# A change to a kernel

A Trainium2 kernel in Tile. Each change is traced through the code before it is run; then its result is given, and at the end why.

## The inputs

The reference program's inputs, by name, type and shape:

~~~text
L0_attn_hidden_states: float32 [2, 1024, 512]
L0_attn_Wq: float32 [512, 1024]
L0_attn_Wk: float32 [512, 1024]
L0_attn_Wv: float32 [512, 2048]
L0_attn_Wg: float32 [512, 2048]
L0_attn_Ws: float32 [512, 1024]
L0_attn_Wo: float32 [2048, 512]
L0_attn_g_norm_weight: float32 [128]
L0_ffn_w_router: float32 [2, 512]
L0_ffn_w_fc: float32 [2, 2048, 512]
L0_ffn_w_proj: float32 [2, 512, 2048]
~~~

## The kernel

This version passes the check below.

~~~python
from contextlib import ExitStack
import concourse.bass as bass
import concourse.tile as tile
from concourse.ap import dram_disjoint_views
from concourse import mybir
from concourse.bass import ts
from concourse.masks import make_identity
from concourse._compat import with_exitstack
F32 = mybir.dt.float32
AF = mybir.ActivationFunctionType
ALU = mybir.AluOpType
AX = mybir.AxisListType
P = 128
B, T, D = 2, 1024, 512
NT = B * T // P
NBLK = B * T // 512
DC = D // P
NE, HID = 2, 2048
HQ = 512
NHQ = HID // HQ
H, DK, DV, M = 16, 64, 128, 64
HG = 4
NG = H // HG
NPR = HG // 2
NC = T // P
EPS = 1e-5
PASSES = (4, 4, 4, 2, 2, 1)
NPASS = len(PASSES)
STARTS = [P * sum(PASSES[:j]) for j in range(NPASS)]
NSLOT = P * sum(PASSES)
REGION = NSLOT + P
ROW = D + 4
NOTOK = 1 << 20
GROUPS = (4, 4, 4, 2, 1, 1)
@with_exitstack
def tile_macaron(
    ctx: ExitStack,
    tc: tile.TileContext,
    x_in: bass.AP,
    w_fc: bass.AP,
    w_proj: bass.AP,
    w_router: bass.AP,
    w_q: bass.AP,
    w_ks: bass.AP,
    w_v: bass.AP,
    w_g: bass.AP,
    w_o: bass.AP,
    g_norm: bass.AP,
    out: bass.AP,
):
    nc = tc.nc
    PSUM = bass.MemoryType.PSUM
    const = ctx.enter_context(tc.tile_pool(name="const", bufs=1))
    xpool = ctx.enter_context(tc.tile_pool(name="xres", bufs=1))
    xtp = ctx.enter_context(tc.tile_pool(name="xnT", bufs=NBLK))
    wpool = ctx.enter_context(tc.tile_pool(name="weights", bufs=7))
    work = ctx.enter_context(tc.tile_pool(name="work", bufs=2))
    small = ctx.enter_context(tc.tile_pool(name="small", bufs=3))
    ps2 = ctx.enter_context(tc.tile_pool(name="ps2", bufs=2, space=PSUM))
    ps1 = ctx.enter_context(tc.tile_pool(name="ps1", bufs=1, space=PSUM))
    rows = xpool.tile([P, NT, ROW], F32, tag="x", name="x")
    x = [rows[:, i, 0:D] for i in range(NT)]
    for i in range(NT):
        nc.sync.dma_start(out=x[i], in_=x_in[i])
    ident = const.tile([P, P], F32, tag="ident", name="ident")
    make_identity(nc, ident)
    ones = const.tile([P, P], F32, tag="ones", name="ones")
    nc.gpsimd.memset(ones, 1.0)
    causal = const.tile([P, NPR, P], F32, tag="causal", name="causal")
    for h in range(NPR):
        nc.gpsimd.affine_select(
            out=causal[:, h, :],
            in_=ones,
            pattern=[[1, P]],
            compare_op=ALU.is_ge,
            fill=0.0,
            base=0,
            channel_multiplier=-1,
        )
    eps = const.tile([P, 1], F32, tag="eps", name="eps")
    nc.gpsimd.memset(eps, EPS)
    strict = const.tile([P, P], F32, tag="strict", name="strict")
    nc.gpsimd.tensor_tensor(strict, causal[:, 0, :], ident, ALU.subtract)
    wr = const.tile([P, DC, NE], F32, tag="wr", name="wr")
    nc.sync.dma_start(out=wr.rearrange("p c e -> p (c e)"), in_=w_router)
    wdif = const.tile([P, DC], F32, tag="wdif", name="wdif")
    nc.vector.tensor_tensor(wdif, wr[:, :, 0], wr[:, :, 1], ALU.subtract)
    wd = const.tile([P, D], F32, tag="wd", name="wd")
    wdp = ps1.tile([P, D], F32, tag="st", name="wdp")
    for dc in range(DC):
        dg = small.tile([P, P], F32, tag="dg", name=f"dg{dc}", bufs=2)
        nc.vector.tensor_scalar(dg, ident, wdif[:, dc : dc + 1], None, ALU.mult)
        nc.tensor.matmul(wdp[:, ts(dc, P)], lhsT=ones, rhs=dg, start=True, stop=True)
    nc.scalar.copy(wd, wdp)
    toki = const.tile([P, NT], mybir.dt.int32, tag="toki", name="toki")
    nc.gpsimd.iota(toki, pattern=[[P, NT]], base=0, channel_multiplier=1)
    tokid = const.tile([P, NT], F32, tag="tokid", name="tokid")
    nc.gpsimd.tensor_copy(tokid, toki)
    tili = const.tile([P, NT], mybir.dt.int32, tag="tili", name="tili")
    nc.gpsimd.iota(tili, pattern=[[P, NT]], base=0, channel_multiplier=0)
    tile0 = const.tile([P, NT], F32, tag="tile0", name="tile0")
    nc.gpsimd.tensor_copy(tile0, tili)
    zero16 = const.tile([P, NT], F32, tag="zero16", name="zero16")
    nc.gpsimd.memset(zero16, 0.0)
    caps = const.tile([P, NPASS], F32, tag="caps", name="caps")
    starts = const.tile([P, NPASS], F32, tag="starts", name="starts")
    least = const.tile([P, 5], F32, tag="least", name="least")
    for j in range(NPASS):
        nc.gpsimd.memset(caps[:, j : j + 1], float(PASSES[j]))
        nc.gpsimd.memset(starts[:, j : j + 1], float(STARTS[j] // P))
    for j, v in enumerate((4, 8, 12, 2, 4)):
        nc.gpsimd.memset(least[:, j : j + 1], float(v))
    nc.gpsimd.tensor_copy(
        rows[:, :, ROW - 1 : ROW].bitcast(mybir.dt.int32), toki.unsqueeze(2)
    )
    blank = const.tile([P, ROW], F32, tag="blank", name="blank")
    nc.gpsimd.memset(blank[:, 0 : ROW - 1], 0.0)
    nc.gpsimd.memset(blank[:, ROW - 1 : ROW].bitcast(mybir.dt.int32), NOTOK)
    gn = const.tile([P, 1], F32, tag="gn", name="gn")
    nc.sync.dma_start(out=gn, in_=g_norm)
    gnh = const.tile([P, 1], F32, tag="gnh", name="gnh")
    nc.vector.tensor_scalar(gnh, gn, 0.5, None, ALU.mult)
    sk_st, sv_st = [], []
    for b in range(B):
        sk = const.tile([P, NPR, 2 * M], F32, tag=f"sk{b}", name=f"sk{b}")
        sv = const.tile([P, NPR, 2 * DV], F32, tag=f"sv{b}", name=f"sv{b}")
        nc.gpsimd.memset(sk, 0.0)
        nc.gpsimd.memset(sv, 0.0)
        sk_st.append(sk)
        sv_st.append(sv)
    xs = tc.dram_tile([NE * REGION, ROW], F32, name="xs")
    xs_views = dram_disjoint_views(xs, NT + NE)
    x1 = tc.dram_tile([NT * P, D], F32, name="x1")
    x1_views = dram_disjoint_views(x1, NSLOT // P)
    out_views = dram_disjoint_views(out.rearrange("n p d -> (n p) d"), NSLOT // P)
    def load_w(src, name):
        t = wpool.tile([P, src.shape[1]], F32, tag="w", name=name)
        nc.sync.dma_start(out=t, in_=src)
        return t
    def norm_stats(blk, ph):
        mv = small.tile([P, 4, 2], F32, tag="mv", name=f"mv{ph}_{blk}")
        for j in range(4):
            st = small.tile([P, 6], F32, tag="bnst", name=f"bnst{ph}_{blk}_{j}")
            nc.vector.bn_stats(st, x[blk * 4 + j])
            nc.vector.bn_aggr(mv[:, j, :], st)
        rstd = small.tile([P, 4], F32, tag="rstd", name=f"rstd{ph}_{blk}")
        nc.scalar.activation(rstd, mv[:, :, 1], AF.Sqrt, bias=eps)
        nc.vector.reciprocal(rstd, rstd)
        return mv, rstd
    def layernorm_T(blk, ph):
        mv, rstd = norm_stats(blk, ph)
        xT = xtp.tile([P, DC, 512], F32, tag="xnT", name=f"xnT{ph}_{blk}")
        for j in range(4):
            xn = work.tile([P, D], F32, tag="og", name=f"xn{ph}_{blk}_{j}")
            nc.vector.tensor_scalar(
                xn, x[blk * 4 + j], mv[:, j, 0:1], rstd[:, j : j + 1],
                ALU.subtract, ALU.mult,
            )
            tp = ps1.tile([P, DC, P], F32, tag="tr", name=f"lt{ph}_{blk}_{j}")
            for dc in range(DC):
                nc.tensor.transpose(tp[:, dc, :], xn[:, ts(dc, P)], ident)
            nc.scalar.copy(xT[:, :, ts(j, P)], tp)
        return xT
    A_TAGS = ("kET", "v", "sg", "msk")
    OP_TAGS = ((ps2, "at"), (ps2, "at"), (ps1, "ok"), (ps1, "ov"))
    def small_t(shape, tag, name, dt=F32, bufs=2):
        return small.tile(shape, dt, tag=tag, name=name, bufs=bufs)
    def sort_tokens(ph):
        V = nc.vector
        e1 = small_t([P, NT], "e1", f"e1{ph}")
        run = small_t([P, NT], "run", f"run{ph}")
        before = small_t([P, NT], "bef", f"bef{ph}")
        pos = small_t([P, NT], "pos", f"pos{ph}", mybir.dt.int32)
        i0 = 0
        for n in GROUPS:
            g = slice(i0, i0 + n)
            nm = f"{ph}_{i0}"
            for i in range(i0, i0 + n):
                st = small.tile([P, 6], F32, tag="bnst", name=f"bnst{ph}_{i}")
                nc.vector.bn_stats(st, x[i])
                nc.vector.bn_aggr(rows[:, i, D : D + 2], st)
                prod = work.tile([P, D], F32, tag="oT", name=f"pr{ph}_{i}")
                nc.vector.scalar_tensor_tensor(
                    prod, x[i], rows[:, i, D : D + 1], wd, ALU.subtract, ALU.mult,
                    accum_out=rows[:, i, D + 2 : D + 3],
                )
            V.tensor_scalar(e1[:, g].unsqueeze(2), rows[:, g, D + 2 : D + 3], 0.0, None, ALU.is_lt)
            rstd = rows[:, g, D + 1 : D + 2]
            nc.scalar.activation(rstd, rstd, AF.Sqrt, bias=eps)
            V.reciprocal(rstd, rstd)
            V.tensor_tensor_scan(
                run[:, g], e1[:, g], zero16[:, 0:n],
                run[:, i0 - 1 : i0] if i0 else 0.0, ALU.add, ALU.add,
            )
            V.tensor_tensor(before[:, g], run[:, g], e1[:, g], ALU.subtract)
            rp = ps1.tile([P, NT], F32, tag="st", name=f"rp{nm}")
            nc.tensor.matmul(rp[:, 0:n], lhsT=strict, rhs=e1[:, g], start=True, stop=False)
            nc.tensor.matmul(rp[:, 0:n], lhsT=ones, rhs=before[:, g], start=False, stop=True)
            if i0 + n == NT:
                total = ps1.tile([P, 1], F32, tag="ok", name=f"n1{ph}")
                nc.tensor.matmul(total, lhsT=ones, rhs=run[:, NT - 1 : NT], start=True, stop=True)
            r0 = small_t([P, n], "r0", f"r0{nm}")
            r1 = small_t([P, n], "r1", f"r1{nm}")
            V.tensor_tensor(r0, tokid[:, g], rp[:, 0:n], ALU.subtract)
            V.scalar_tensor_tensor(r1, rp[:, 0:n], float(REGION), r0, ALU.add, ALU.subtract)
            V.tensor_tensor(r1, r1, e1[:, g], ALU.mult)
            V.tensor_tensor(pos[:, g], r0, r1, ALU.add)
            for i in range(i0, i0 + n):
                nc.gpsimd.indirect_dma_start(
                    out=xs_views[i][:, :],
                    out_offset=bass.IndirectOffsetOnAxis(ap=pos[:, i : i + 1], axis=0),
                    in_=rows[:, i, :],
                    in_offset=None,
                )
            i0 += n
        n1 = small_t([P, 1], "n1", f"n1s{ph}")
        V.tensor_copy(n1, total)
        tab = small_t([P, 2 + 2 * NPASS], "tab", f"tab{ph}", mybir.dt.int32)
        V.tensor_scalar(tab[:, 0:1], n1, -1.0, float(NT * P), ALU.mult, ALU.add)
        V.tensor_scalar(tab[:, 1:2], n1, float(REGION), None, ALU.add)
        k0 = small_t([P, 1], "k0", f"k0{ph}")
        lt = small_t([P, NT], "lt", f"lt{ph}")
        V.tensor_scalar(lt, tile0, n1, float(NT * P), ALU.add, ALU.is_lt)
        V.tensor_reduce(k0, lt, AX.X, ALU.add)
        tk = small_t([P, NPASS], "tk", f"tk{ph}")
        q = small_t([P, 1], "q", f"q{ph}")
        V.tensor_scalar(tk[:, 0:3], least[:, 0:3], k0, None, ALU.is_le)
        V.tensor_reduce(q, tk[:, 0:3], AX.X, ALU.add)
        V.scalar_tensor_tensor(k0, q, -4.0, k0, ALU.mult, ALU.add)
        V.tensor_scalar(tk[:, 3:5], least[:, 3:5], k0, None, ALU.is_le)
        V.tensor_reduce(q, tk[:, 3:5], AX.X, ALU.add)
        V.scalar_tensor_tensor(tk[:, 5:6], q, -2.0, k0, ALU.mult, ALU.add)
        V.tensor_scalar(tab[:, 2 : 2 + NPASS], tk, -1.0, 1.0, ALU.mult, ALU.add)
        own = small_t([P, NPASS], "own", f"own{ph}")
        f0 = small_t([P, NPASS], "f0", f"f0{ph}")
        f1 = small_t([P, NPASS], "f1", f"f1{ph}")
        V.tensor_tensor(f1, tk, caps, ALU.mult)
        V.tensor_tensor_scan(own, f1, zero16[:, 0:NPASS], 0.0, ALU.add, ALU.add)
        V.tensor_tensor(f0, own, f1, ALU.subtract)
        V.tensor_tensor(f1, starts, f0, ALU.subtract)
        V.tensor_scalar(f1, f1, float(REGION // P), None, ALU.add)
        V.tensor_tensor(f0, f0, f1, ALU.subtract)
        V.tensor_tensor(f0, f0, tk, ALU.mult)
        V.tensor_tensor(f0, f0, f1, ALU.add)
        V.tensor_scalar(tab[:, 2 + NPASS :], f0, float(P), None, ALU.mult)
        ld = nc.sync.value_load
        for e in range(NE):
            end = ld(tab[0:1, e : e + 1], min_val=e * REGION, max_val=e * REGION + NT * P)
            for t in range(1 + e):
                nc.sync.dma_start(
                    out=xs_views[NT + e][bass.ds(end + t * P, P), :], in_=blank
                )
        first = [
            ld(tab[0:1, 2 + NPASS + j : 3 + NPASS + j], min_val=0, max_val=NE * REGION - PASSES[j] * P)
            for j in range(NPASS)
        ]
        ex = [ld(tab[0:1, 2 + j : 3 + j], min_val=0, max_val=1) for j in range(NPASS)]
        return first, ex
    def ffn(ph, views):
        first, ex = sort_tokens(ph)
        def load_tokens(ps):
            n = PASSES[ps]
            raw = xtp.tile([P, n, ROW], F32, tag="xnT", name=f"xs{ph}_{ps}")
            nc.sync.dma_start(
                out=raw, in_=xs[bass.ds(first[ps], n * P), :].rearrange("(j p) f -> p j f", p=P)
            )
            return raw
        def transpose_tokens(ps, raw):
            n = PASSES[ps]
            mw = small_t([P, n], "mw", f"mw{ph}_{ps}")
            d = small_t([P, n], "d", f"d{ph}_{ps}")
            nc.vector.tensor_tensor(
                d.unsqueeze(2), raw[:, :, D + 1 : D + 2], raw[:, :, D + 2 : D + 3], ALU.mult
            )
            nc.vector.scalar_tensor_tensor(mw, d, -1.0, d, ALU.mult, ALU.min)
            nc.scalar.activation(mw, mw, AF.Exp)
            nc.vector.tensor_scalar(mw, mw, 2.0, 2.0, ALU.mult, ALU.add)
            nc.vector.reciprocal(mw, mw)
            xT = xtp.tile([P, DC, n * P], F32, tag="xnT", name=f"xsT{ph}_{ps}")
            for j in range(n):
                xn = work.tile([P, D], F32, tag="og", name=f"xn{ph}_{ps}_{j}")
                nc.vector.tensor_scalar(
                    xn, raw[:, j, 0:D], raw[:, j, D : D + 1], raw[:, j, D + 1 : D + 2],
                    ALU.subtract, ALU.mult,
                )
                tp = ps1.tile([P, DC, P], F32, tag="tr", name=f"lt{ph}_{ps}_{j}")
                for dc in range(DC):
                    nc.tensor.transpose(tp[:, dc, :], xn[:, ts(dc, P)], ident)
                nc.scalar.copy(xT[:, :, ts(j, P)], tp)
            return xT, mw
        def load_expert(src, e, ck, name):
            t = wpool.tile([P, src.shape[2]], F32, tag="w", name=name)
            nc.sync.dma_start(
                out=t, in_=src[bass.ds(e * NHQ + ck, 1), :, :].rearrange("o p f -> p (o f)")
            )
            return t
        def hidden(ps, ck, xT, wfc):
            n = PASSES[ps] * P
            a = []
            for hc in range(HQ // P):
                nm = f"{ph}_{ps}_{ck}_{hc}"
                hp = ps2.tile([P, n], F32, tag="pj", name=f"hp{nm}")
                for dc in range(DC):
                    nc.tensor.matmul(
                        hp,
                        lhsT=wfc[:, dc * HQ + hc * P : dc * HQ + (hc + 1) * P],
                        rhs=xT[:, dc, :],
                        start=(dc == 0), stop=(dc == DC - 1),
                    )
                r = work.tile([P, n], F32, tag="th", name=f"r{nm}")
                nc.scalar.activation(r, hp, AF.Relu, scale=0.5)
                t = work.tile([P, n], F32, tag="sq", name=f"t{nm}")
                nc.vector.scalar_tensor_tensor(t, hp, 0.5, r, ALU.mult, ALU.add)
                at = work.tile([P, n], F32, tag=A_TAGS[hc], name=f"a{nm}", bufs=3)
                nc.scalar.activation(at, t, AF.Square)
                a.append(at)
            return a
        def project(ps, ck, a, wp, ops, raw, mw):
            for j in range(PASSES[ps]):
                if ck == 0:
                    pool, tag = OP_TAGS[j]
                    ops.append(pool.tile([P, D], F32, tag=tag, name=f"op{ph}_{ps}_{j}"))
                for hc in range(HQ // P):
                    nc.tensor.matmul(
                        ops[j], lhsT=a[hc][:, ts(j, P)], rhs=wp[:, ts(hc, D)],
                        start=(ck == 0 and hc == 0), stop=(ck == NHQ - 1 and hc == HQ // P - 1),
                    )
                if ck == NHQ - 1:
                    y = raw[:, j, 0:D]
                    nc.vector.scalar_tensor_tensor(
                        y, ops[j], mw[:, j : j + 1], y, ALU.mult, ALU.add
                    )
                    tok = raw[:, j, ROW - 1 : ROW].bitcast(mybir.dt.int32)
                    nc.gpsimd.indirect_dma_start(
                        out=views[STARTS[ps] // P + j],
                        out_offset=bass.IndirectOffsetOnAxis(ap=tok, axis=0),
                        in_=y,
                        in_offset=None,
                        bounds_check=NT * P - 1,
                        oob_is_err=False,
                    )
        raw = load_tokens(0)
        xT, mw = transpose_tokens(0, raw)
        pending = None
        for ps in range(NPASS):
            ops = []
            for ck in range(NHQ):
                wfc = load_expert(w_fc, ex[ps], ck, f"wfc{ph}_{ps}_{ck}")
                wp = load_expert(w_proj, ex[ps], ck, f"wp{ph}_{ps}_{ck}")
                if ck == 1 and ps + 1 < NPASS:
                    raw_next = load_tokens(ps + 1)
                a = hidden(ps, ck, xT, wfc)
                if ck == NHQ - 1 and ps + 1 < NPASS:
                    xT_next, mw_next = transpose_tokens(ps + 1, raw_next)
                if pending is not None:
                    project(*pending)
                pending = (ps, ck, a, wp, ops, raw, mw)
            raw, xT, mw = raw_next, xT_next, mw_next
        project(*pending)
    class Unit:
        pass
    def attention(ph):
        xT = []
        for blk in range(NBLK):
            for j in range(4):
                i = blk * 4 + j
                dma = nc.scalar if blk == 0 else nc.gpsimd
                dma.dma_start(out=x[i], in_=x1[ts(i, P), :])
            xT.append(layernorm_T(blk, ph))
        weights = {}
        def group_weights(g):
            if g not in weights:
                wq = wpool.tile([P, DC * HG * DK], F32, tag="wq", name=f"wq{g}", bufs=2)
                nc.sync.dma_start(out=wq, in_=w_q[g])
                weights[g] = (
                    load_w(w_ks[g], f"wks{g}"), wq, load_w(w_v[g], f"wv{g}"),
                    load_w(w_g[g], f"wg{g}"), load_w(w_o[g], f"wo{g}"),
                )
            return weights[g]
        def project_tokens(u, w, name):
            pj = ps2.tile([P, 512], F32, tag="pj", name=f"{name}{u.nm}")
            for dc in range(DC):
                nc.tensor.matmul(
                    pj, lhsT=xT[u.blk][:, dc, ts(u.c % 4, P)], rhs=w[:, ts(dc, 512)],
                    start=(dc == 0), stop=(dc == DC - 1),
                )
            return pj
        def keys_slots(u):
            pj = project_tokens(u, u.wks, "pks")
            u.k = work.tile([P, HG * DK], F32, tag="k", name=f"k{u.nm}")
            nc.scalar.copy(u.k, pj[:, 0 : HG * DK])
            u.E = work.tile([P, HG * M], F32, tag="E", name=f"E{u.nm}", bufs=3)
            nc.vector.tensor_scalar(u.E, pj[:, HG * DK :], -32.0, 32.0, ALU.max, ALU.min)
            nc.scalar.activation(u.E, u.E, AF.Exp)
        def values(u):
            pj = project_tokens(u, u.wv, "pv")
            u.v = work.tile([P, HG * DV], F32, tag="v", name=f"v{u.nm}", bufs=3)
            nc.scalar.copy(u.v, pj)
        def gates(u):
            pj = project_tokens(u, u.wg, "pg")
            th = work.tile([P, HG * DV], F32, tag="th", name=f"th{u.nm}")
            nc.scalar.activation(th, pj, AF.Tanh, scale=0.5)
            u.sg = work.tile([P, HG * DV], F32, tag="sg", name=f"sg{u.nm}", bufs=3)
            nc.vector.scalar_tensor_tensor(u.sg, th, 1.0, pj, ALU.add, ALU.mult)
        def queries(u, prev):
            if u.c % 4:
                u.qT = prev.qT
                return
            u.qT = work.tile([P, NPR, 512], F32, tag="qT", name=f"qT{u.nm}")
            for pr in range(NPR):
                pj = ps2.tile([P, 512], F32, tag="pj", name=f"pq{u.nm}_{pr}")
                for dc in range(DC):
                    c0 = dc * HG * DK + pr * P
                    nc.tensor.matmul(
                        pj, lhsT=u.wq[:, c0 : c0 + P], rhs=xT[u.blk][:, dc, :],
                        start=(dc == 0), stop=(dc == DC - 1),
                    )
                nc.scalar.mul(u.qT[:, pr, :], pj, DK ** -0.5)
        def transpose_keys_slots(u):
            tp = ps1.tile([P, 2 * NPR, P], F32, tag="tr", name=f"tk{u.nm}")
            for pr in range(NPR):
                nc.tensor.transpose(tp[:, pr, :], u.k[:, ts(pr, P)], ident)
                nc.tensor.transpose(tp[:, NPR + pr, :], u.E[:, ts(pr, P)], ident)
            u.kET = work.tile([P, 2 * NPR, P], F32, tag="kET", name=f"kET{u.nm}", bufs=3)
            nc.scalar.copy(u.kET, tp)
        def masked_products(u, name, lT, rT):
            m = work.tile([P, HG, P], F32, tag="msk", name=f"{name}{u.nm}", bufs=3)
            for j in range(2):
                r = slice(j * 64, (j + 1) * 64)
                pp = ps2.tile([P, NPR, P], F32, tag="at", name=f"{name}p{u.nm}_{j}")
                for pr in range(NPR):
                    nc.tensor.matmul(
                        pp[:, pr, :], lhsT=lT[r, pr, :], rhs=rT[r, pr, :],
                        start=True, stop=True,
                    )
                nc.vector.tensor_tensor(m[:, ts(j, NPR), :], pp, causal[:, 0:NPR, :], ALU.mult)
            return m
        def scores(u):
            u.A = masked_products(
                u, "A", u.kET[:, 0:NPR, :], u.qT[:, :, ts(u.c % 4, P)]
            )
        def running_sum(u, prev):
            if u.c == 1:
                u.acc = prev.E
            elif u.c > 1:
                u.acc = work.tile([P, HG * M], F32, tag="acc", name=f"acc{u.nm}")
                nc.gpsimd.tensor_tensor(u.acc, prev.acc, prev.E, ALU.add)
            cp = ps1.tile([P, HG * M], F32, tag="st", name=f"cp{u.nm}")
            nc.tensor.matmul(cp, lhsT=causal[:, 0, :], rhs=u.E, start=True, stop=(u.c == 0))
            if u.c:
                nc.tensor.matmul(cp, lhsT=ones, rhs=u.acc, start=False, stop=True)
            u.rC = work.tile([P, HG, M], F32, tag="rC", name=f"rC{u.nm}")
            nc.vector.reciprocal(u.rC, cp.rearrange("p (h m) -> p h m", h=HG))
        def slot_scores(u):
            op = ps1.tile([P, HG, M], F32, tag="ok", name=f"ok{u.nm}")
            for pr in range(NPR):
                if u.c:
                    nc.tensor.matmul(
                        op[:, 2 * pr : 2 * pr + 2, :].rearrange("p h m -> p (h m)"),
                        lhsT=u.qT[:, pr, ts(u.c % 4, P)], rhs=sk_st[u.b][:, pr, :],
                        start=True, stop=False,
                    )
                for h in (2 * pr, 2 * pr + 1):
                    nc.tensor.matmul(
                        op[:, h, :], lhsT=u.A[:, h % 2 * NPR + pr, :], rhs=u.E[:, ts(h, M)],
                        start=(u.c == 0), stop=(u.c == 0 or h % 2 == 1),
                    )
            s = work.tile([P, HG, M], F32, tag="e", name=f"e{u.nm}")
            nc.vector.tensor_tensor(s, op, u.rC, ALU.mult)
            mx = small.tile([P, HG, 1], F32, tag="mx", name=f"mx{u.nm}")
            nc.vector.tensor_reduce(mx, s, AX.X, ALU.max)
            nc.vector.tensor_tensor(s, s, mx.to_broadcast([P, HG, M]), ALU.subtract)
            nc.scalar.activation(s, s, AF.Exp)
            u.rs = small.tile([P, HG, 1], F32, tag="rs", name=f"rs{u.nm}")
            nc.vector.tensor_reduce(u.rs, s, AX.X, ALU.add)
            nc.vector.reciprocal(u.rs, u.rs)
            nc.vector.tensor_tensor(s, s, u.rC, ALU.mult)
            u.u = s
        def update_key_state(u):
            if u.c == NC - 1:
                return
            sp = ps1.tile([P, NPR, 2 * M], F32, tag="st", name=f"skp{u.nm}")
            for pr in range(NPR):
                nc.tensor.matmul(
                    sp[:, pr, :], lhsT=u.k[:, ts(pr, P)], rhs=u.E[:, ts(pr, P)],
                    start=True, stop=True,
                )
            for j in range(2):
                r, m = slice(j * DK, (j + 1) * DK), ts(j, M)
                st = sk_st[u.b][r, :, m]
                if u.c == 0:
                    nc.vector.tensor_copy(st, sp[r, :, m])
                else:
                    nc.vector.tensor_tensor(st, sp[r, :, m], st, ALU.add)
        def transpose_u(u):
            tp = ps1.tile([P, NPR, P], F32, tag="tr", name=f"tu{u.nm}")
            for pr in range(NPR):
                nc.tensor.transpose(
                    tp[:, pr, :], u.u[:, 2 * pr : 2 * pr + 2, :].rearrange("p h m -> p (h m)"), ident
                )
            u.uT = work.tile([P, NPR, P], F32, tag="uT", name=f"uT{u.nm}")
            nc.scalar.copy(u.uT, tp)
        def slot_weights(u):
            u.Bm = masked_products(u, "B", u.kET[:, NPR:, :], u.uT)
        def outputs(u):
            op = ps1.tile([P, HG, DV], F32, tag="ov", name=f"ov{u.nm}")
            for pr in range(NPR):
                if u.c:
                    nc.tensor.matmul(
                        op[:, 2 * pr : 2 * pr + 2, :].rearrange("p h v -> p (h v)"),
                        lhsT=u.uT[:, pr, :], rhs=sv_st[u.b][:, pr, :],
                        start=True, stop=False,
                    )
                for h in (2 * pr, 2 * pr + 1):
                    nc.tensor.matmul(
                        op[:, h, :], lhsT=u.Bm[:, h % 2 * NPR + pr, :], rhs=u.v[:, ts(h, DV)],
                        start=(u.c == 0), stop=(u.c == 0 or h % 2 == 1),
                    )
            sq = work.tile([P, HG, DV], F32, tag="sq", name=f"sq{u.nm}")
            nc.scalar.activation(sq, op, AF.Square)
            ms = small.tile([P, HG, 1], F32, tag="ms", name=f"ms{u.nm}")
            nc.vector.tensor_reduce(ms, sq, AX.X, ALU.add)
            nc.vector.tensor_tensor(ms, ms, u.rs, ALU.mult)
            nc.vector.tensor_tensor(ms, ms, u.rs, ALU.mult)
            nc.scalar.activation(ms, ms, AF.Sqrt, bias=eps, scale=1.0 / DV)
            nc.vector.reciprocal(ms, ms)
            nc.vector.tensor_tensor(ms, ms, u.rs, ALU.mult)
            sg = u.sg.rearrange("p (h v) -> p h v", h=HG)
            nc.gpsimd.tensor_tensor(sg, sg, ms.to_broadcast([P, HG, DV]), ALU.mult)
            u.og = work.tile([P, HG, DV], F32, tag="og", name=f"og{u.nm}")
            nc.vector.tensor_tensor(u.og, op, sg, ALU.mult)
        def update_value_state(u):
            if u.c == NC - 1:
                return
            sp = ps1.tile([P, NPR, 2 * DV], F32, tag="st", name=f"svp{u.nm}")
            for pr in range(NPR):
                nc.tensor.matmul(
                    sp[:, pr, :], lhsT=u.E[:, ts(pr, P)], rhs=u.v[:, ts(pr, 2 * DV)],
                    start=True, stop=True,
                )
            for j in range(2):
                r, v = slice(j * M, (j + 1) * M), ts(j, DV)
                st = sv_st[u.b][r, :, v]
                if u.c == 0:
                    nc.vector.tensor_copy(st, sp[r, :, v])
                else:
                    nc.vector.tensor_tensor(st, sp[r, :, v], st, ALU.add)
        def transpose_out(u):
            tp = ps1.tile([P, HG, P], F32, tag="tr", name=f"to{u.nm}")
            for h in range(HG):
                nc.tensor.transpose(tp[:, h, :], u.og[:, h, :], ident)
            u.oT = work.tile([P, HG, P], F32, tag="oT", name=f"oT{u.nm}")
            nc.scalar.activation(u.oT, tp, AF.Copy, scale=gnh)
        def project_out(u):
            pj = ps2.tile([P, D], F32, tag="pj", name=f"po{u.nm}")
            for h in range(HG):
                nc.tensor.matmul(
                    pj, lhsT=u.oT[:, h, :], rhs=u.wo[:, ts(h, D)],
                    start=(h == 0), stop=(h == HG - 1),
                )
            nc.vector.tensor_tensor(x[u.i], pj, x[u.i], ALU.add)
        units = []
        for g in range(NG):
            for b in range(B):
                for c in range(NC):
                    u = Unit()
                    u.g, u.b, u.c = g, b, c
                    u.i = b * NC + c
                    u.blk = u.i // 4
                    u.nm = f"_{g}_{u.i}"
                    units.append(u)
        n = len(units)
        for i in range(n + 2):
            cur = units[i] if i < n else None
            mid = units[i - 1] if 1 <= i <= n else None
            old = units[i - 2] if i >= 2 else None
            if mid:
                slot_scores(mid)
            if cur:
                cur.wks, cur.wq, cur.wv, cur.wg, cur.wo = group_weights(cur.g)
                keys_slots(cur)
            if old:
                transpose_out(old)
            if cur:
                values(cur)
            if old:
                project_out(old)
            if mid:
                transpose_u(mid)
                update_key_state(mid)
            if cur:
                gates(cur)
                transpose_keys_slots(cur)
                queries(cur, mid)
            if mid:
                slot_weights(mid)
            if cur:
                running_sum(cur, mid)
                scores(cur)
            if mid:
                outputs(mid)
                update_value_state(mid)
    ffn(0, x1_views)
    attention(1)
    ffn(2, out_views)
def kernel(**inputs):
    import numpy as np
    import concourse.bacc as bacc
    from concourse.bass_utils import run_bass_kernel_spmd
    a = {k.removeprefix("L0_"): np.asarray(v) for k, v in inputs.items()}
    def columns(w, per):
        return w.reshape(DC, P, -1, per).transpose(2, 1, 0, 3)
    fc = a["ffn_w_fc"].reshape(NE, NHQ, HQ, DC, P).transpose(0, 1, 4, 3, 2)
    proj = a["ffn_w_proj"].reshape(NE, D, NHQ, HQ // P, P).transpose(0, 2, 4, 3, 1)
    ks = np.concatenate(
        [columns(a["attn_Wk"], HG * DK), columns(a["attn_Ws"], HG * M)], axis=3
    )
    laid = {
        "x": a["attn_hidden_states"].reshape(NT, P, D),
        "w_fc": fc.reshape(NE * NHQ, P, DC * HQ),
        "w_proj": proj.reshape(NE * NHQ, P, HQ // P * D),
        "w_router": a["ffn_w_router"].reshape(NE, DC, P).transpose(2, 1, 0).reshape(P, DC * NE),
        "w_q": columns(a["attn_Wq"], HG * DK).reshape(NG, P, -1),
        "w_ks": ks.reshape(NG, P, -1),
        "w_v": columns(a["attn_Wv"], HG * DV).reshape(NG, P, -1),
        "w_g": columns(a["attn_Wg"], HG * DV).reshape(NG, P, -1),
        "w_o": a["attn_Wo"].reshape(NG, HG, DV, D).transpose(0, 2, 1, 3).reshape(NG, P, -1),
        "g_norm": a["attn_g_norm_weight"].reshape(P, 1),
    }
    nc = bacc.Bacc("TRN2", target_bir_lowering=False, num_devices=1)
    arrays, args = {}, []
    for name, v in laid.items():
        v = np.ascontiguousarray(v)
        arrays[f"in_{name}_dram"] = v
        args.append(
            nc.dram_tensor(f"in_{name}_dram", v.shape, mybir.dt.from_np(v.dtype), kind="ExternalInput").ap()
        )
    args.append(nc.dram_tensor("out_0_dram", (NT, P, D), F32, kind="ExternalOutput").ap())
    with tile.TileContext(nc) as tc:
        tile_macaron(tc, *args)
    r = run_bass_kernel_spmd(nc, [arrays], core_ids=[0])
    return r.results[0]["out_0_dram"].reshape(B, T, D)
~~~

## The check

Each version is built for the chip and then run in the instruction-level simulator with its race detector on. The run must end, and the outputs must be finite and agree with the reference within bounds. A version can fail by a data race, a semaphore race, a deadlock, NaN or inf, wrong values, a read of memory that it has not written, or a refusal by the build. The simulator fills memory that was never written with NaN and refuses most reads of bytes that still belong to an earlier tile. Tile gives a tile its slot at its first write; tiles of one tag take their slots in the order in which the code first writes them, while other ready work may be reordered; a deadlock over slots is found when the kernel is built. The race detector takes semaphore waits and drains, with what follows from them, as order. Queue order serves between TensorE's matmuls and transposes, except in the row-tile case below; on another engine it does not order a compute instruction's write after an earlier compute instruction's read, whatever the distance. It also counts as data races, when nothing orders them, two engines on one PSUM bank and 32-partition quadrant, reads included; two matmuls from different row tiles of one tiling mode into one bank and quadrant; and two Pool instructions in which different Q7 cores both read or both write the same 16 partitions, the cores being counted from each operand's start partition. A wait on an engine's compute instruction covers its earlier compute instructions. Most reads of SBUF or PSUM bytes last written under another tensor's name are refused, padding included.

## Change 1, to the kernel above

~~~diff
--- before.py
+++ after.py
@@ -24,14 +24,13 @@
 NPR = HG // 2
 NC = T // P
 EPS = 1e-5
-PASSES = (4, 4, 4, 2, 2, 1)
-NPASS = len(PASSES)
-STARTS = [P * sum(PASSES[:j]) for j in range(NPASS)]
-NSLOT = P * sum(PASSES)
+NSLOT = 17 * P
 REGION = NSLOT + P
 ROW = D + 4
 NOTOK = 1 << 20
-GROUPS = (4, 4, 4, 2, 1, 1)
+FIRST = ((2, 4, 4, 4, 2, 1), (4, 4, 4, 2, 2), 1)
+LAST = ((4, 4, 4, 2, 2, 1), (4, 4, 4, 2, 1, 1), 2)
+NPASS = 6
 @with_exitstack
 def tile_macaron(
     ctx: ExitStack,
@@ -60,8 +59,13 @@
     ps1 = ctx.enter_context(tc.tile_pool(name="ps1", bufs=1, space=PSUM))
     rows = xpool.tile([P, NT, ROW], F32, tag="x", name="x")
     x = [rows[:, i, 0:D] for i in range(NT)]
+    wrow = wpool.tile([P, P, DC, NE], F32, tag="wq", name="wrow", bufs=2)
+    nc.scalar.dma_start(
+        out=wrow.rearrange("p q c e -> p (q c e)"),
+        in_=w_router.rearrange("q f -> (q f)").unsqueeze(0).to_broadcast([P, P * DC * NE]),
+    )
     for i in range(NT):
-        nc.sync.dma_start(out=x[i], in_=x_in[i])
+        (nc.scalar if 0 < i < 4 else nc.sync).dma_start(out=x[i], in_=x_in[i])
     ident = const.tile([P, P], F32, tag="ident", name="ident")
     make_identity(nc, ident)
     ones = const.tile([P, P], F32, tag="ones", name="ones")
@@ -81,17 +85,12 @@
     nc.gpsimd.memset(eps, EPS)
     strict = const.tile([P, P], F32, tag="strict", name="strict")
     nc.gpsimd.tensor_tensor(strict, causal[:, 0, :], ident, ALU.subtract)
-    wr = const.tile([P, DC, NE], F32, tag="wr", name="wr")
-    nc.sync.dma_start(out=wr.rearrange("p c e -> p (c e)"), in_=w_router)
-    wdif = const.tile([P, DC], F32, tag="wdif", name="wdif")
-    nc.vector.tensor_tensor(wdif, wr[:, :, 0], wr[:, :, 1], ALU.subtract)
-    wd = const.tile([P, D], F32, tag="wd", name="wd")
-    wdp = ps1.tile([P, D], F32, tag="st", name="wdp")
-    for dc in range(DC):
-        dg = small.tile([P, P], F32, tag="dg", name=f"dg{dc}", bufs=2)
-        nc.vector.tensor_scalar(dg, ident, wdif[:, dc : dc + 1], None, ALU.mult)
-        nc.tensor.matmul(wdp[:, ts(dc, P)], lhsT=ones, rhs=dg, start=True, stop=True)
-    nc.scalar.copy(wd, wdp)
+    wd = const.tile([P, DC, P], F32, tag="wd", name="wd")
+    nc.vector.tensor_tensor(
+        wd, wrow[:, :, :, 0].rearrange("p q c -> p c q"),
+        wrow[:, :, :, 1].rearrange("p q c -> p c q"), ALU.subtract,
+    )
+    wd = wd.rearrange("p c q -> p (c q)")
     toki = const.tile([P, NT], mybir.dt.int32, tag="toki", name="toki")
     nc.gpsimd.iota(toki, pattern=[[P, NT]], base=0, channel_multiplier=1)
     tokid = const.tile([P, NT], F32, tag="tokid", name="tokid")
@@ -102,14 +101,6 @@
     nc.gpsimd.tensor_copy(tile0, tili)
     zero16 = const.tile([P, NT], F32, tag="zero16", name="zero16")
     nc.gpsimd.memset(zero16, 0.0)
-    caps = const.tile([P, NPASS], F32, tag="caps", name="caps")
-    starts = const.tile([P, NPASS], F32, tag="starts", name="starts")
-    least = const.tile([P, 5], F32, tag="least", name="least")
-    for j in range(NPASS):
-        nc.gpsimd.memset(caps[:, j : j + 1], float(PASSES[j]))
-        nc.gpsimd.memset(starts[:, j : j + 1], float(STARTS[j] // P))
-    for j, v in enumerate((4, 8, 12, 2, 4)):
-        nc.gpsimd.memset(least[:, j : j + 1], float(v))
     nc.gpsimd.tensor_copy(
         rows[:, :, ROW - 1 : ROW].bitcast(mybir.dt.int32), toki.unsqueeze(2)
     )
@@ -137,26 +128,21 @@
         t = wpool.tile([P, src.shape[1]], F32, tag="w", name=name)
         nc.sync.dma_start(out=t, in_=src)
         return t
-    def norm_stats(blk, ph):
-        mv = small.tile([P, 4, 2], F32, tag="mv", name=f"mv{ph}_{blk}")
-        for j in range(4):
-            st = small.tile([P, 6], F32, tag="bnst", name=f"bnst{ph}_{blk}_{j}")
-            nc.vector.bn_stats(st, x[blk * 4 + j])
-            nc.vector.bn_aggr(mv[:, j, :], st)
-        rstd = small.tile([P, 4], F32, tag="rstd", name=f"rstd{ph}_{blk}")
-        nc.scalar.activation(rstd, mv[:, :, 1], AF.Sqrt, bias=eps)
-        nc.vector.reciprocal(rstd, rstd)
-        return mv, rstd
     def layernorm_T(blk, ph):
-        mv, rstd = norm_stats(blk, ph)
         xT = xtp.tile([P, DC, 512], F32, tag="xnT", name=f"xnT{ph}_{blk}")
         for j in range(4):
-            xn = work.tile([P, D], F32, tag="og", name=f"xn{ph}_{blk}_{j}")
-            nc.vector.tensor_scalar(
-                xn, x[blk * 4 + j], mv[:, j, 0:1], rstd[:, j : j + 1],
-                ALU.subtract, ALU.mult,
-            )
-            tp = ps1.tile([P, DC, P], F32, tag="tr", name=f"lt{ph}_{blk}_{j}")
+            nm = f"{ph}_{blk}_{j}"
+            i = blk * 4 + j
+            st = small.tile([P, 6], F32, tag="bnst", name=f"bnst{nm}")
+            nc.vector.bn_stats(st, x[i])
+            mv = small.tile([P, 2], F32, tag="mv", name=f"mv{nm}")
+            nc.vector.bn_aggr(mv, st)
+            rstd = small.tile([P, 1], F32, tag="rstd", name=f"rstd{nm}")
+            nc.scalar.activation(rstd, mv[:, 1:2], AF.Sqrt, bias=eps)
+            nc.vector.reciprocal(rstd, rstd)
+            xn = work.tile([P, D], F32, tag="og", name=f"xn{nm}")
+            nc.vector.tensor_scalar(xn, x[i], mv[:, 0:1], rstd, ALU.subtract, ALU.mult)
+            tp = ps1.tile([P, DC, P], F32, tag="tr", name=f"lt{nm}")
             for dc in range(DC):
                 nc.tensor.transpose(tp[:, dc, :], xn[:, ts(dc, P)], ident)
             nc.scalar.copy(xT[:, :, ts(j, P)], tp)
@@ -165,29 +151,48 @@
     OP_TAGS = ((ps2, "at"), (ps2, "at"), (ps1, "ok"), (ps1, "ov"))
     def small_t(shape, tag, name, dt=F32, bufs=2):
         return small.tile(shape, dt, tag=tag, name=name, bufs=bufs)
-    def sort_tokens(ph):
-        V = nc.vector
-        e1 = small_t([P, NT], "e1", f"e1{ph}")
-        run = small_t([P, NT], "run", f"run{ph}")
-        before = small_t([P, NT], "bef", f"bef{ph}")
-        pos = small_t([P, NT], "pos", f"pos{ph}", mybir.dt.int32)
-        i0 = 0
-        for n in GROUPS:
+    def load_expert(src, e, ck, name):
+        t = wpool.tile([P, src.shape[2]], F32, tag="w", name=name)
+        nc.sync.dma_start(
+            out=t, in_=src[bass.ds(e * NHQ + ck, 1), :, :].rearrange("o p f -> p (o f)")
+        )
+        return t
+    class Mixture:
+        def __init__(self, ph, plan):
+            self.ph = ph
+            self.passes, self.groups, self.lead = plan
+            self.starts = [sum(self.passes[:j]) for j in range(NPASS)]
+            self.e1 = small_t([P, NT], "e1", f"e1{ph}")
+            self.run = small_t([P, NT], "run", f"run{ph}")
+            self.before = small_t([P, NT], "bef", f"bef{ph}")
+            self.pos = small_t([P, NT], "pos", f"pos{ph}", mybir.dt.int32)
+            self.own = small_t([P, NPASS], "own", f"own{ph}")
+            self.seen = self.ranked = self.done = 0
+        def feed(self):
+            V, i = nc.vector, self.seen
+            nm = f"{self.ph}_{i}"
+            st = small.tile([P, 6], F32, tag="bnst", name=f"bnst{nm}")
+            V.bn_stats(st, x[i])
+            V.bn_aggr(rows[:, i, D : D + 2], st)
+            prod = work.tile([P, D], F32, tag="prod", name=f"pr{nm}", bufs=1)
+            V.scalar_tensor_tensor(
+                prod, x[i], rows[:, i, D : D + 1], wd, ALU.subtract, ALU.mult,
+                accum_out=rows[:, i, D + 2 : D + 3],
+            )
+            self.seen += 1
+            if self.seen == self.ranked + self.groups[self.done]:
+                self.rank(self.groups[self.done])
+                self.done += 1
+                if self.done == self.lead:
+                    self.lead_pass()
+                elif self.done == len(self.groups):
+                    self.rest()
+        def rank(self, n):
+            V, ph, e1, run, before = nc.vector, self.ph, self.e1, self.run, self.before
+            i0 = self.ranked
             g = slice(i0, i0 + n)
             nm = f"{ph}_{i0}"
-            for i in range(i0, i0 + n):
-                st = small.tile([P, 6], F32, tag="bnst", name=f"bnst{ph}_{i}")
-                nc.vector.bn_stats(st, x[i])
-                nc.vector.bn_aggr(rows[:, i, D : D + 2], st)
-                prod = work.tile([P, D], F32, tag="oT", name=f"pr{ph}_{i}")
-                nc.vector.scalar_tensor_tensor(
-                    prod, x[i], rows[:, i, D : D + 1], wd, ALU.subtract, ALU.mult,
-                    accum_out=rows[:, i, D + 2 : D + 3],
-                )
             V.tensor_scalar(e1[:, g].unsqueeze(2), rows[:, g, D + 2 : D + 3], 0.0, None, ALU.is_lt)
-            rstd = rows[:, g, D + 1 : D + 2]
-            nc.scalar.activation(rstd, rstd, AF.Sqrt, bias=eps)
-            V.reciprocal(rstd, rstd)
             V.tensor_tensor_scan(
                 run[:, g], e1[:, g], zero16[:, 0:n],
                 run[:, i0 - 1 : i0] if i0 else 0.0, ALU.add, ALU.add,
@@ -196,75 +201,99 @@
             rp = ps1.tile([P, NT], F32, tag="st", name=f"rp{nm}")
             nc.tensor.matmul(rp[:, 0:n], lhsT=strict, rhs=e1[:, g], start=True, stop=False)
             nc.tensor.matmul(rp[:, 0:n], lhsT=ones, rhs=before[:, g], start=False, stop=True)
-            if i0 + n == NT:
-                total = ps1.tile([P, 1], F32, tag="ok", name=f"n1{ph}")
-                nc.tensor.matmul(total, lhsT=ones, rhs=run[:, NT - 1 : NT], start=True, stop=True)
             r0 = small_t([P, n], "r0", f"r0{nm}")
             r1 = small_t([P, n], "r1", f"r1{nm}")
             V.tensor_tensor(r0, tokid[:, g], rp[:, 0:n], ALU.subtract)
             V.scalar_tensor_tensor(r1, rp[:, 0:n], float(REGION), r0, ALU.add, ALU.subtract)
             V.tensor_tensor(r1, r1, e1[:, g], ALU.mult)
-            V.tensor_tensor(pos[:, g], r0, r1, ALU.add)
+            V.tensor_tensor(self.pos[:, g], r0, r1, ALU.add)
+            rstd = rows[:, g, D + 1 : D + 2]
+            nc.scalar.activation(rstd, rstd, AF.Sqrt, bias=eps)
+            V.reciprocal(rstd, rstd)
             for i in range(i0, i0 + n):
                 nc.gpsimd.indirect_dma_start(
                     out=xs_views[i][:, :],
-                    out_offset=bass.IndirectOffsetOnAxis(ap=pos[:, i : i + 1], axis=0),
+                    out_offset=bass.IndirectOffsetOnAxis(ap=self.pos[:, i : i + 1], axis=0),
                     in_=rows[:, i, :],
                     in_offset=None,
                 )
-            i0 += n
-        n1 = small_t([P, 1], "n1", f"n1s{ph}")
-        V.tensor_copy(n1, total)
-        tab = small_t([P, 2 + 2 * NPASS], "tab", f"tab{ph}", mybir.dt.int32)
-        V.tensor_scalar(tab[:, 0:1], n1, -1.0, float(NT * P), ALU.mult, ALU.add)
-        V.tensor_scalar(tab[:, 1:2], n1, float(REGION), None, ALU.add)
-        k0 = small_t([P, 1], "k0", f"k0{ph}")
-        lt = small_t([P, NT], "lt", f"lt{ph}")
-        V.tensor_scalar(lt, tile0, n1, float(NT * P), ALU.add, ALU.is_lt)
-        V.tensor_reduce(k0, lt, AX.X, ALU.add)
-        tk = small_t([P, NPASS], "tk", f"tk{ph}")
-        q = small_t([P, 1], "q", f"q{ph}")
-        V.tensor_scalar(tk[:, 0:3], least[:, 0:3], k0, None, ALU.is_le)
-        V.tensor_reduce(q, tk[:, 0:3], AX.X, ALU.add)
-        V.scalar_tensor_tensor(k0, q, -4.0, k0, ALU.mult, ALU.add)
-        V.tensor_scalar(tk[:, 3:5], least[:, 3:5], k0, None, ALU.is_le)
-        V.tensor_reduce(q, tk[:, 3:5], AX.X, ALU.add)
-        V.scalar_tensor_tensor(tk[:, 5:6], q, -2.0, k0, ALU.mult, ALU.add)
-        V.tensor_scalar(tab[:, 2 : 2 + NPASS], tk, -1.0, 1.0, ALU.mult, ALU.add)
-        own = small_t([P, NPASS], "own", f"own{ph}")
-        f0 = small_t([P, NPASS], "f0", f"f0{ph}")
-        f1 = small_t([P, NPASS], "f1", f"f1{ph}")
-        V.tensor_tensor(f1, tk, caps, ALU.mult)
-        V.tensor_tensor_scan(own, f1, zero16[:, 0:NPASS], 0.0, ALU.add, ALU.add)
-        V.tensor_tensor(f0, own, f1, ALU.subtract)
-        V.tensor_tensor(f1, starts, f0, ALU.subtract)
-        V.tensor_scalar(f1, f1, float(REGION // P), None, ALU.add)
-        V.tensor_tensor(f0, f0, f1, ALU.subtract)
-        V.tensor_tensor(f0, f0, tk, ALU.mult)
-        V.tensor_tensor(f0, f0, f1, ALU.add)
-        V.tensor_scalar(tab[:, 2 + NPASS :], f0, float(P), None, ALU.mult)
-        ld = nc.sync.value_load
-        for e in range(NE):
-            end = ld(tab[0:1, e : e + 1], min_val=e * REGION, max_val=e * REGION + NT * P)
-            for t in range(1 + e):
-                nc.sync.dma_start(
-                    out=xs_views[NT + e][bass.ds(end + t * P, P), :], in_=blank
-                )
-        first = [
-            ld(tab[0:1, 2 + NPASS + j : 3 + NPASS + j], min_val=0, max_val=NE * REGION - PASSES[j] * P)
-            for j in range(NPASS)
-        ]
-        ex = [ld(tab[0:1, 2 + j : 3 + j], min_val=0, max_val=1) for j in range(NPASS)]
-        return first, ex
-    def ffn(ph, views):
-        first, ex = sort_tokens(ph)
-        def load_tokens(ps):
-            n = PASSES[ps]
-            raw = xtp.tile([P, n, ROW], F32, tag="xnT", name=f"xs{ph}_{ps}")
+            self.ranked += n
+        def count(self, name):
+            total = ps1.tile([P, 1], F32, tag="ok", name=f"{name}p{self.ph}")
+            n = self.ranked
+            nc.tensor.matmul(total, lhsT=ones, rhs=self.run[:, n - 1 : n], start=True, stop=True)
+            return total
+        def lead_pass(self):
+            V, ph, own = nc.vector, self.ph, self.own
+            half = self.passes[0] * P
+            total = self.count("nl")
+            tab = small_t([P, 2], "ltab", f"ltab{ph}", mybir.dt.int32)
+            V.tensor_scalar(own[:, 0:1], total, float(half), None, ALU.is_lt)
+            V.tensor_scalar(tab[:, 0:1], total, float(half), None, ALU.is_ge)
+            V.tensor_scalar(tab[:, 1:2], total, float(half), float(REGION), ALU.is_ge, ALU.mult)
+            ld = nc.sync.value_load
+            self.ex = [ld(tab[0:1, 0:1], min_val=0, max_val=1)]
+            self.first = [ld(tab[0:1, 1:2], min_val=0, max_val=REGION)]
+            self.wfc0 = load_expert(w_fc, self.ex[0], 0, f"wfc{ph}_0_0")
+            self.raw0 = self.load_tokens(0)
+        def load_tokens(self, ps):
+            n = self.passes[ps]
+            raw = xtp.tile([P, n, ROW], F32, tag="xnT", name=f"xs{self.ph}_{ps}")
             nc.sync.dma_start(
-                out=raw, in_=xs[bass.ds(first[ps], n * P), :].rearrange("(j p) f -> p j f", p=P)
+                out=raw,
+                in_=xs[bass.ds(self.first[ps], n * P), :].rearrange("(j p) f -> p j f", p=P),
             )
             return raw
+        def rest(self):
+            V, ph, own = nc.vector, self.ph, self.own
+            n1 = small_t([P, 1], "n1", f"n1s{ph}")
+            V.tensor_copy(n1, self.count("n1"))
+            tab = small_t([P, 2 + 2 * NPASS], "tab", f"tab{ph}", mybir.dt.int32)
+            V.tensor_scalar(tab[:, 0:1], n1, -1.0, float(NT * P), ALU.mult, ALU.add)
+            V.tensor_scalar(tab[:, 1:2], n1, float(REGION), None, ALU.add)
+            k = small_t([P, 1], "k", f"k{ph}")
+            lt = small_t([P, NT], "lt", f"lt{ph}")
+            V.tensor_scalar(lt, tile0, n1, float(NT * P), ALU.add, ALU.is_lt)
+            V.tensor_reduce(k, lt, AX.X, ALU.add)
+            for j, cap in enumerate(self.passes):
+                if j:
+                    V.tensor_scalar(own[:, j : j + 1], k, float(cap), None, ALU.is_ge)
+                if j < NPASS - 1:
+                    V.scalar_tensor_tensor(k, own[:, j : j + 1], -float(cap), k, ALU.mult, ALU.add)
+            f0 = small_t([P, 1], "f0", f"f0{ph}")
+            f1 = small_t([P, 1], "f1", f"f1{ph}")
+            f = small_t([P, NPASS], "f", f"f{ph}")
+            V.tensor_scalar(f0, own[:, 0:1], float(self.passes[0] * P), None, ALU.mult)
+            for j in range(1, NPASS):
+                start = float(self.starts[j] * P + REGION)
+                V.tensor_scalar(f1, f0, -1.0, start, ALU.mult, ALU.add)
+                V.scalar_tensor_tensor(f[:, j : j + 1], f0, 2.0, own[:, j : j + 1], ALU.mult, ALU.mult)
+                V.scalar_tensor_tensor(
+                    f[:, j : j + 1], own[:, j : j + 1], -start, f[:, j : j + 1], ALU.mult, ALU.add
+                )
+                V.tensor_tensor(f[:, j : j + 1], f[:, j : j + 1], f1, ALU.add)
+                if j < NPASS - 1:
+                    V.scalar_tensor_tensor(
+                        f0, own[:, j : j + 1], float(self.passes[j] * P), f0, ALU.mult, ALU.add
+                    )
+            V.tensor_scalar(tab[:, 2 : 2 + NPASS], own, -1.0, 1.0, ALU.mult, ALU.add)
+            V.tensor_copy(tab[:, 3 + NPASS :], f[:, 1:])
+            ld = nc.sync.value_load
+            for e in range(NE):
+                end = ld(tab[0:1, e : e + 1], min_val=e * REGION, max_val=e * REGION + NT * P)
+                for t in range(1 + e):
+                    nc.sync.dma_start(
+                        out=xs_views[NT + e][bass.ds(end + t * P, P), :], in_=blank
+                    )
+            for j in range(1, NPASS):
+                self.first.append(ld(
+                    tab[0:1, 2 + NPASS + j : 3 + NPASS + j],
+                    min_val=0, max_val=NE * REGION - self.passes[j] * P,
+                ))
+                self.ex.append(ld(tab[0:1, 2 + j : 3 + j], min_val=0, max_val=1))
+    def ffn(m, views, feed_rest):
+        ph, PASSES = m.ph, m.passes
+        first, ex = m.first, m.ex
         def transpose_tokens(ps, raw):
             n = PASSES[ps]
             mw = small_t([P, n], "mw", f"mw{ph}_{ps}")
@@ -288,12 +317,6 @@
                     nc.tensor.transpose(tp[:, dc, :], xn[:, ts(dc, P)], ident)
                 nc.scalar.copy(xT[:, :, ts(j, P)], tp)
             return xT, mw
-        def load_expert(src, e, ck, name):
-            t = wpool.tile([P, src.shape[2]], F32, tag="w", name=name)
-            nc.sync.dma_start(
-                out=t, in_=src[bass.ds(e * NHQ + ck, 1), :, :].rearrange("o p f -> p (o f)")
-            )
-            return t
         def hidden(ps, ck, xT, wfc):
             n = PASSES[ps] * P
             a = []
@@ -332,23 +355,27 @@
                     )
                     tok = raw[:, j, ROW - 1 : ROW].bitcast(mybir.dt.int32)
                     nc.gpsimd.indirect_dma_start(
-                        out=views[STARTS[ps] // P + j],
+                        out=views[m.starts[ps] + j],
                         out_offset=bass.IndirectOffsetOnAxis(ap=tok, axis=0),
                         in_=y,
                         in_offset=None,
                         bounds_check=NT * P - 1,
                         oob_is_err=False,
                     )
-        raw = load_tokens(0)
-        xT, mw = transpose_tokens(0, raw)
         pending = None
         for ps in range(NPASS):
             ops = []
             for ck in range(NHQ):
-                wfc = load_expert(w_fc, ex[ps], ck, f"wfc{ph}_{ps}_{ck}")
+                if ps == 0 and ck == 0:
+                    wfc, raw = m.wfc0, m.raw0
+                    xT, mw = transpose_tokens(0, raw)
+                    while feed_rest and m.seen < NT:
+                        m.feed()
+                else:
+                    wfc = load_expert(w_fc, ex[ps], ck, f"wfc{ph}_{ps}_{ck}")
                 wp = load_expert(w_proj, ex[ps], ck, f"wp{ph}_{ps}_{ck}")
                 if ck == 1 and ps + 1 < NPASS:
-                    raw_next = load_tokens(ps + 1)
+                    raw_next = m.load_tokens(ps + 1)
                 a = hidden(ps, ck, xT, wfc)
                 if ck == NHQ - 1 and ps + 1 < NPASS:
                     xT_next, mw_next = transpose_tokens(ps + 1, raw_next)
@@ -359,12 +386,12 @@
         project(*pending)
     class Unit:
         pass
-    def attention(ph):
+    def attention(ph, then):
         xT = []
         for blk in range(NBLK):
             for j in range(4):
                 i = blk * 4 + j
-                dma = nc.scalar if blk == 0 else nc.gpsimd
+                dma = nc.scalar if blk == 0 else nc.sync
                 dma.dma_start(out=x[i], in_=x1[ts(i, P), :])
             xT.append(layernorm_T(blk, ph))
         weights = {}
@@ -559,6 +586,8 @@
                     start=(h == 0), stop=(h == HG - 1),
                 )
             nc.vector.tensor_tensor(x[u.i], pj, x[u.i], ALU.add)
+            if u.g == NG - 1:
+                then.feed()
         units = []
         for g in range(NG):
             for b in range(B):
@@ -600,9 +629,13 @@
             if mid:
                 outputs(mid)
                 update_value_state(mid)
-    ffn(0, x1_views)
-    attention(1)
-    ffn(2, out_views)
+    first_mixture = Mixture(0, FIRST)
+    last_mixture = Mixture(2, LAST)
+    for i in range(FIRST[1][0]):
+        first_mixture.feed()
+    ffn(first_mixture, x1_views, True)
+    attention(1, last_mixture)
+    ffn(last_mixture, out_views, False)
 def kernel(**inputs):
     import numpy as np
     import concourse.bacc as bacc
~~~

### Trace

**Step 1, the hunks.**
- Constants: PASSES, STARTS and GROUPS become FIRST and LAST, each with six passes, groups and a lead index; NSLOT stays 17·P.
- `wrow` takes tag "wq"; x loads 1 to 3 move to the scalar queue.
- `wd` comes from a subtraction of views of `wrow`; `wdp`, `dg`, `wr` and `wdif` go.
- `caps`, `starts` and `least` go.
- `layernorm_T` computes statistics per tile.
- `Mixture` replaces `sort_tokens`: `feed`, `rank`, `count` (bank "ok"), `lead_pass`, `rest`; new tags "prod", "ltab", "k" and "f".
- `ffn` takes `m`, its pass 0 uses `wfc0` and `raw0`, and the feeds of tiles 4 to 15 sit inside it.
- Attention loads blocks 1 to 3 on sync; `project_out` calls `then.feed()` when `u.g == NG - 1`.

**Step 2, wd.** The source is `w_router` [128, 8], flattened to 1024 contiguous elements and repeated with step 0 over 128 partitions; a DMA source may repeat. The tile is 128·4·2·4 = 4096 B, and wq is 4·4·64·4 = 4096 B, so the tag does not grow. The result is wd[p, c, q] = w[q,c,0] − w[q,c,1]. The old product placed wdif[q,c] at column c·128+q with the same sign. Layout and values agree. Both SBUF inputs start at partition 0, so the quadrant warning on two-input Vector instructions is not met.

**Step 3, space.** The added tag "prod" is 2048 B. In bytes per partition, padded to 32:
- const before: 13408; now minus 64 (wr, wdif) and 96, giving 13248.
- rows: 16·516·4 = 33024. xnT: 4·8256 = 33024.
- weights: 7·8192 + 2·4096 = 65536.
- work before: og, oT, th, sq 16384; kET, v, sg, msk 24576; k 2048; E 3072; qT 8192; acc, rC, e, uT 8192; in all 62464. Now 64512.
- small before: about 3072; minus dg 1024, tk and q 128, plus ltab 64 and f 64, giving 2048.

The sum is 211392. The Trainium skill's SBUF page gives about 208 KiB usable. It fits by about 1,400 B. PSUM tags are unchanged: pj and at at two each, tr, st, ok and ov at one each, eight banks.

**Step 4, does the lead pass choose an expert with enough rows?** FIRST: lead is 1, `ranked` is 4, 512 tokens, half = 256. A total of 255 sets own to 1, and expert 0 has 257 rows for the 256 read. A total of 256 gives ex = 1, first = 2304, and expert 1 has exactly 256. LAST: lead is 2, 1024 tokens, half = 512, by the same argument. Every row read has been scattered by groups already ranked. `count` uses `run[:, n - 1 : n]` with n already raised by `self.ranked += n`, so column 3 or 7, which is written. Upper bounds 1 and REGION hold.

**Step 5, the greedy table.** k = ceil(n0/128). FIRST with own0 = 1: k−2 lies in 0..14, to be made from 4,4,4,2,1. For k−2 = 14 the picks are 4,4,4,2,0; for 3 they are 2,1. With own0 = 0, n1 ≥ 256 gives k ≤ 14, also representable. LAST: with own0 = 1, k−4 ≤ 12 from 4,4,2,2,1; 12 = 4+4+2+2 and 11 = 4+4+2+1. With own0 = 0, k ≤ 12. All end at zero remainder.

Expert 1 gets 17 − k0 tiles. Where both counts are multiples of 128 this is k1 + 1, reaching n1+128; otherwise k1. Two blank tiles at REGION+n1 cover both. Expert 0 needs at most 127 blank rows and gets 128.

**Step 6, the first-row formula.** For own = 1: 2·f0 − start + start − f0 = f0. For own = 0: f1 = REGION + starts·128 − f0. Trip j = 1 of FIRST with own0 = 0: f0 = 0, f1 = 2304 + 256, just behind the lead rows. Trip j = 5 ends at most at REGION + 17·128, within 2·REGION. f[:, 0] and tab[:, 8] are never written; are they read? `V.tensor_copy(tab[:, 3 + NPASS :], f[:, 1:])` moves five columns and the loads start at j = 1. Neither is read. All six own columns are written before the `tab[:, 2 : 2 + NPASS]` line.

**Step 7, DRAM order on xs.** New: `load_tokens(0)` reads xs before views 4 to 15 and the blanks are written. Scatters 0 to 3 precede it as tracked writes. Later scatters write xs views after a tracked read. Their rows are disjoint in fact too: in the region of the lead pass's expert they begin at its running count, at least the rows the lead pass reads, and the other expert's rows lie in the other region. Between phases, a phase-2 scatter may hit rows that a phase-0 blank or another view's scatter wrote. The phase-0 loads of passes 1 to 5 read xs after all of those, and the phase-2 scatters follow those reads. The chain stands.

Are all 516 columns written before a scatter? x, D and D+1 by `bn_aggr`, D+2 by `accum_out`, the last by iota's copy; rstd is moved in `rank` but still stands ahead of the scatter loop. They are.

**Step 8, feeds inside attention.** `project_out(old)` with g = 3 runs for i = 0..15 in order, after the final add to x[i], and `seen` follows i. Groups sum to 16 in both plans, so `self.groups[self.done]` never runs past its end. `x[u.i]` is not added to afterwards.

**Step 9, slots and cycles.** Phase-2 `raw0` is the fifth xnT tile while attention holds four. It is written at i = 7; xT[0] is last used by unit i = 3 of group 3, already traced. It can be freed with no dependence on `raw0`. `wfc0` takes a "w" slot: group 3 holds four of seven and group 2's are finished, so no later attention weight queues behind it. Bank "ok": the `slot_scores(mid)` tile is read by its multiply before `count` writes, and `count` is consumed before the next one. Bank "st": the previous `svp` has been read by the state update; `rp` is read by r0 and r1 before `update_key_state`. In ffn 0 the `n1` count takes "ok" before `project` first opens ops[2]; FIRST pass 0 has only two tiles. On sync, the lead's value loads wait for Vector work that depends on x loads placed ahead of them. No cycle is visible.

**Step 10, names.** `first = m.first` and `ex = m.ex` are the same lists that `rest` appends to, so ex[1..5] exist in ffn 0 after the feed loop. `raw, xT, mw` are set at ps = 0, ck = 0 before `pending`. `m.starts` counts tiles, as the views do; the highest is 16 of 17. The per-tile layernorm uses mv[:, 1:2] with eps and keeps its values. `own`, `e1`, `run` and `pos` have two buffers, one per phase.

**Step 11, weighing.** No fault survived. The riskiest new access is the early read of xs with scatters still to come; it is closed by the tracked order between `load_tokens(0)` and the later `xs_views` writes, with row disjointness from `float(half)` in `lead_pass`. Residual doubt lies in how the builder treats partly written views and in the about 1,400 B of slack. The forecast is a pass.

Verdict before the run: it passes the check (chance of passing: 82 in 100).

### Result

The version passed the check. It also gave the right result on a Trainium2 chip.

## Why change 1 passed

A near version read memory that it had not written, or went out of bounds:

~~~text
RuntimeError: Attempt to read data for sbuf tensor k0_411 (id: 88) accessed memory that's uninitialized
~~~

From that version to this one:

~~~diff
--- before.py
+++ after.py
@@ -252,16 +252,13 @@
             V.tensor_scalar(tab[:, 0:1], n1, -1.0, float(NT * P), ALU.mult, ALU.add)
             V.tensor_scalar(tab[:, 1:2], n1, float(REGION), None, ALU.add)
-            k = small_t([P, NPASS], "k", f"k{ph}")
+            k = small_t([P, 1], "k", f"k{ph}")
             lt = small_t([P, NT], "lt", f"lt{ph}")
             V.tensor_scalar(lt, tile0, n1, float(NT * P), ALU.add, ALU.is_lt)
-            V.tensor_reduce(k[:, 0:1], lt, AX.X, ALU.add)
+            V.tensor_reduce(k, lt, AX.X, ALU.add)
             for j, cap in enumerate(self.passes):
                 if j:
-                    V.tensor_scalar(own[:, j : j + 1], k[:, j - 1 : j], float(cap), None, ALU.is_ge)
+                    V.tensor_scalar(own[:, j : j + 1], k, float(cap), None, ALU.is_ge)
                 if j < NPASS - 1:
-                    V.scalar_tensor_tensor(
-                        k[:, j + 1 : j + 2] if j else k[:, 0:1], own[:, j : j + 1], -float(cap),
-                        k[:, max(j - 1, 0) : max(j, 1)], ALU.mult, ALU.add,
-                    )
+                    V.scalar_tensor_tensor(k, own[:, j : j + 1], -float(cap), k, ALU.mult, ALU.add)
             f0 = small_t([P, 1], "f0", f"f0{ph}")
             f1 = small_t([P, 1], "f1", f"f1{ph}")
~~~

In `rest`, the greedy choice of passes carries one running remainder through six trips, and every trip must read a value that an earlier line wrote. Here `k` is a [P, 1] tile. `V.tensor_reduce(k, lt, AX.X, ALU.add)` writes all of it, and each `V.scalar_tensor_tensor(k, own[:, j : j + 1], -float(cap), k, ...)` rewrites it in place. Each `is_ge` test therefore reads the remainder left by the trip before, and `own` gets a true 0 or 1 in every column. Column 0 of `own` comes earlier, from `lead_pass`.

The near version spread the remainder over columns. Trip 0 wrote `k[:, 0:1]`. Trip 1 read column 0 but wrote `k[:, j + 1 : j + 2]`, which is column 2. Trip 2 then tested `k[:, j - 1 : j]`, column 1, which no line ever writes. The message names tensor `k0_411` and says "uninitialized", which fits that read; it gives no column or instruction, so trip 2 is likely by the code. The deciding rule, that most reads of never-written bytes are refused, this one among them, comes from the check, and the message shows it applied.

What a chip would do with the near version: not run. By the code, its choice of expert and row start would rest on leftover bytes.

The trace in hindsight. The forecast was right. Step 6 came nearest, asking which columns of `f`, `tab` and `own` are written before they are read. It never put that question to `k`; step 5 ran the greedy loop by value only and took the remainder as sound, so the place where the near version failed was not closed by a line. Step 5 is loose, not false, in "k−2 lies in 0..14": with own0 = 1 expert 0 has at least 257 rows, so k is at least 3 and the tight range is 1..14. The space sum recounts to 211392 B, about 1,400 B below the usable space of about 212,800. The pass settles both doubts of step 11 for the checker: that slack, and the partly written views. It also bears out step 6 on the partly written `f` and `tab`.

To carry over. When a table computation is rewritten as a loop over a running value, list for each of the first three trips which column is written and which is read next, and confirm that every column read has a writer.
